# A change to a kernel

A Trainium2 kernel in Tile for eight cores. Each change is traced through the code before it is run; then its result is given, and at the end why.

## The inputs

From the reference program:

~~~python
kernel_name = 'mk_vit_tower_d1_tok_img2048_r4_a6f3b7'
~~~

The reference program's inputs, by name, type and shape, before any split over the cores:

~~~text
x: bfloat16 [16, 192, 64, 2]
L0_tok_log_dt: bfloat16 [192]
L0_tok_B_ri: bfloat16 [192, 64, 2]
L0_tok_inv_A_real: bfloat16 [192, 64]
L0_tok_A_imag: bfloat16 [192, 64]
L0_attn_weight_qkv: bfloat16 [3072, 512]
L0_attn_weight_proj: bfloat16 [512, 2048]
L0_ffn_router_weight: bfloat16 [64, 512]
L0_ffn_router_bias: bfloat16 [64]
L0_ffn_expert_bias: bfloat16 [64, 512]
~~~

## The kernel

This version passes the check below.

~~~python
import math
from contextlib import ExitStack
import ml_dtypes
import numpy as np
from concourse import mybir
from concourse.kernels.custom_comms.mesh import tile_mesh_alltoall_device, tile_mesh_allgather_device
F32 = mybir.dt.float32
I32 = mybir.dt.int32
I16 = mybir.dt.int16
BF16 = mybir.dt.bfloat16
ACT = mybir.ActivationFunctionType
ALU = mybir.AluOpType
AX = mybir.AxisListType
NCORE = 8
B, H, N, L = 16, 192, 64, 512
HL = H // NCORE
CB = B // NCORE
TOK = CB * H
NA = L // 128
NH, NKV, D = 16, 4, 128
E_ = 64
GROUPS = [list(range(8))]
TWO_PI = 2.0 * math.pi
SIN_SCALE = TWO_PI * (1.0 - 1e-6) / 65536.0
NEG = -1.0e30
EPS = 1e-5
def input_shard_spec():
    ax = ("core_a", "core_b", "hbm")
    return {
        "x": (None, ax, None, None),
        "L0_tok_log_dt": (ax,),
        "L0_tok_B_ri": (ax, None, None),
        "L0_tok_inv_A_real": (ax, None),
        "L0_tok_A_imag": (ax, None),
        "L0_attn_weight_qkv": (ax, None),
        "L0_attn_weight_proj": (None, ax),
    }
NW = HL * 128
NG = 2 * HL * NA
B1, B0 = 8, 16
HM = 16
NM = HM * (B1 + B0)
ND = (HL - HM) * 128
KF, KR = 100, 56
MAGIC = 12582912.0
MAGIC_TURN = MAGIC * 65536.0
def _tables():
    bf = ml_dtypes.bfloat16
    df = np.zeros((KF, NW + NG), np.float32)
    dr = np.zeros((KR, NM + NG + ND), np.float32)
    for h in range(HL):
        for piece in range(3):
            row = 32 * piece + h
            df[row, NG + h * 128 : NG + (h + 1) * 128] = np.arange(128) - 64
            for g in range(2):
                o = g * HL * NA + h * NA
                df[row, o : o + NA] = 128.0 * np.arange(NA) + 64
        for piece in range(2):
            row = 32 * piece + h
            if h < HM:
                dr[row, h * B1 : (h + 1) * B1] = B0 * np.arange(B1)
                o = HM * B1 + h * B0
                dr[row, o : o + B0] = np.arange(B0)
            else:
                o = NM + NG + (h - HM) * 128
                dr[row, o : o + 128] = np.arange(128)
            for g in range(2):
                o = g * HL * NA + h * NA
                dr[row, NM + o : NM + o + NA] = 128.0 * np.arange(NA)
    df[96, NG:] = 1.0
    df[97, : HL * NA] = 1.0
    df[98, HL * NA : NG] = 1.0
    df[99, NG:] = 1.0
    off = np.zeros((128, 128), np.float32)
    q = 16384.0
    off[96, 0::2] = q
    off[97, 0::2], off[97, 1::2] = q, -q
    off[98, :] = 2 * q
    off[99] = MAGIC
    swap = np.zeros((128, 128), np.float32)
    swap[np.arange(128), np.arange(128) ^ 1] = 1.0
    ident = np.eye(128, dtype=np.float32)
    i = np.arange(128)
    mask0 = np.where(i[None, :] <= i[:, None], 0.0, NEG)
    mask1 = np.where(np.arange(64)[None, :] <= (i % 64)[:, None], 0.0, NEG)
    consts = np.concatenate([ident, off, swap, mask0, mask1], axis=1)
    return df.astype(bf), dr.astype(bf), consts.astype(bf)
def kernel(tc, ins, outs):
    nc = tc.nc
    out = outs[0]
    df_np, dr_np, consts_np = _tables()
    df_d = nc.inline_tensor(df_np)
    dr_d = nc.inline_tensor(dr_np)
    consts_d = nc.inline_tensor(consts_np)
    x, log_dt, B_ri = ins["x"], ins["L0_tok_log_dt"], ins["L0_tok_B_ri"]
    invA, A_im = ins["L0_tok_inv_A_real"], ins["L0_tok_A_imag"]
    wqkv, wproj = ins["L0_attn_weight_qkv"], ins["L0_attn_weight_proj"]
    wr, rb, eb = ins["L0_ffn_router_weight"], ins["L0_ffn_router_bias"], ins["L0_ffn_expert_bias"]
    V, G, A, T = nc.vector, nc.gpsimd, nc.scalar, nc.tensor
    with ExitStack() as st:
        const = st.enter_context(tc.tile_pool(name="const", bufs=1))
        big = st.enter_context(tc.tile_pool(name="big", bufs=1))
        psum = st.enter_context(tc.psum_pool(name="psum", bufs=1))
        ssm_cm = tc.tile_pool(name="ssm", bufs=1)
        ssm = ssm_cm.__enter__()
        def ps(shape, dt, tag, name):
            return psum.tile(shape, dt, tag=tag, bufs={"q": 3, "s": 2, "t": 1, "o": 2}[tag], name=name)
        aim_b = ssm.tile([HL, N], BF16, name="aim_b")
        inv_b = ssm.tile([HL, N], BF16, name="inv_b")
        ldt_b = ssm.tile([HL, 1], BF16, name="ldt_b")
        bri = ssm.tile([HL, N, 2], BF16, name="bri")
        cst = const.tile([128, 576], BF16, name="cst")
        df = ssm.tile([KF, NW + NG], BF16, name="df")
        dr = ssm.tile([KR, NM + NG + ND], BF16, name="dr")
        xin = ssm.tile([128, 3, N * 2], BF16, name="xin")
        wq_nat = ssm.tile([128, 3, 512], BF16, name="wq_nat")
        wp_nat = const.tile([128, 4, 256], BF16, name="wp_nat")
        wr_nat = const.tile([E_, 512], BF16, name="wr_nat")
        rb_t = const.tile([1, E_], BF16, name="rb_t")
        eb_t = const.tile([E_ + 1, 512], BF16, name="eb_t")
        nc.sync.dma_start(out=inv_b[:], in_=invA[:, :])
        A.dma_start(out=ldt_b[:], in_=log_dt[:].unsqueeze(1))
        nc.sync.dma_start(out=aim_b[:], in_=A_im[:, :])
        A.dma_start(out=cst[:, 0:256], in_=consts_d[:, 0:256])
        nc.sync.dma_start(out=dr[:], in_=dr_d[:, :])
        A.dma_start(out=bri[:], in_=B_ri[:, :, :])
        nc.sync.dma_start(out=df[:, 0:1216], in_=df_d[:, 0:1216])
        nc.sync.dma_start(out=wq_nat[:], in_=wqkv[:, :].rearrange("(j p) f -> p j f", p=128))
        nc.sync.dma_start(
            out=xin[:],
            in_=x[:, :, :, :].rearrange("c h n r -> (c h) (n r)").rearrange("(j p) f -> p j f", p=128),
        )
        nc.sync.dma_start(out=df[:, 1216:], in_=df_d[:, 1216:])
        nc.sync.dma_start(out=cst[:, 256:], in_=consts_d[:, 256:])
        nc.sync.dma_start(out=wp_nat[:], in_=wproj[:, :].rearrange("(m p) e -> p m e", p=128))
        nc.sync.dma_start(out=wr_nat[:], in_=wr[:, :])
        nc.sync.dma_start(out=rb_t[:], in_=rb[:].unsqueeze(0))
        nc.sync.dma_start(out=eb_t[0:E_], in_=eb[:, :])
        ident = cst[:, 0:128]
        swap = cst[:, 256:384]
        mask0 = cst[:, 384:512]
        mask1 = cst[:, 512:576]
        epst = const.tile([128, 1], F32, name="epst")
        G.memset(epst[:], EPS)
        lr = ssm.tile([KR, 128], BF16, name="lr")
        G.memset(lr[:], 0.0)
        onesd = const.tile([128, 128], BF16, name="onesd")
        G.memset(onesd[:], 1.0 / L)
        ones = const.tile([1, 128], BF16, name="ones")
        G.memset(ones[:], 1.0)
        order = tc.manual_schedule(
            engines={mybir.EngineType.PE, mybir.EngineType.DVE, mybir.EngineType.Activation, mybir.EngineType.Pool}
        )
        order.__enter__()
        warm = ssm.tile([1, 1], F32, name="warm")
        A.activation(warm[:], epst[0:1], ACT.Exp)
        P2 = [HL, N, 2]
        def flat(t):
            return t.rearrange("h n r -> h (n r)")
        def two(ap):
            return ap.unsqueeze(2).broadcast_to(P2)
        dt = ssm.tile([HL, 1], F32, name="dt")
        A.activation(dt[:], ldt_b[:], ACT.Exp)
        eA = ssm.tile(P2, F32, name="eA")
        A.activation(eA[:], two(inv_b[:]), ACT.Exp)
        par = ssm.tile([HL, 5, N, 2], BF16, name="par")
        V.tensor_copy(par[:, 0], ldt_b[:].unsqueeze(2).broadcast_to(P2))
        V.tensor_copy(par[:, 1], two(inv_b[:]))
        V.tensor_copy(par[:, 2, :, 0], aim_b[:])
        V.tensor_scalar(par[:, 2, :, 1], aim_b[:], -1.0, None, op0=ALU.mult)
        lf = ssm.tile([128, 128], BF16, name="lf")
        V.tensor_copy(lf[:], cst[:, 128:256])
        f, fr, re = (ssm.tile(P2, F32, name=n) for n in ("f", "fr", "re"))
        V.tensor_scalar(re[:], eA[:], dt[:], -1.0, op0=ALU.mult, op1=ALU.mult)
        V.tensor_scalar(f[:], two(aim_b[:]), dt[:], 65536.0 / TWO_PI, op0=ALU.mult, op1=ALU.mult)
        rrem = ssm.tile(P2, F32, name="rrem")
        G.tensor_copy(lr[0:HL], flat(re[:]))
        G.tensor_tensor(flat(rrem[:]), flat(re[:]), lr[0:HL], op=ALU.subtract)
        G.tensor_copy(lr[32 : 32 + HL], flat(rrem[:]))
        G.tensor_copy(par[:, 3], two(bri[:, :, 0]))
        G.tensor_copy(par[:, 4, :, 0], bri[:, :, 1])
        G.tensor_scalar(par[:, 4, :, 1], bri[:, :, 1], -1.0, 1.0, op0=ALU.mult, op1=ALU.mult)
        V.tensor_scalar(fr[:], f[:], MAGIC_TURN, MAGIC_TURN, op0=ALU.add, op1=ALU.subtract)
        V.tensor_tensor(fr[:], f[:], fr[:], op=ALU.subtract)
        rem = fr
        for piece in range(3):
            view = lf[32 * piece : 32 * piece + HL, :]
            V.tensor_copy(view, flat(rem[:]))
            if piece < 2:
                nxt = ssm.tile(P2, F32, name=f"rem{piece}")
                V.tensor_tensor(flat(nxt[:]), flat(rem[:]), view, op=ALU.subtract)
                rem = nxt
        prT = ps([128, 5, HL], BF16, "o", "prT")
        for j in range(5):
            T.transpose(prT[:, j], flat(par[:, j]), ident[:HL, :HL])
        def small(name, k=1, dtp=F32):
            return ssm.tile([128, k, HL] if k > 1 else [128, HL], dtp, name=name)
        dtT, eAT, pT = small("dtT"), small("eAT"), small("pT", 3)
        A.activation(dtT[:], prT[:, 0], ACT.Exp)
        A.activation(eAT[:], prT[:, 1], ACT.Exp)
        V.tensor_copy(pT[:], prT[:, 2:5])
        aimT, bT = pT[:, 0], pT[:, 1:3]
        yi = small("yi", 2, I32)
        reT = small("reT")
        V.tensor_tensor(reT[:], eAT[:], dtT[:], op=ALU.mult)
        V.scalar_tensor_tensor(yi[:, 0], aimT, 65536.0 / TWO_PI, dtT[:], op0=ALU.mult, op1=ALU.mult)
        V.scalar_tensor_tensor(yi[:, 1], aimT, 32768.0 / TWO_PI, dtT[:], op0=ALU.mult, op1=ALU.mult)
        th = small("th")
        A.activation(th[:], reT[:], ACT.Tanh, scale=-0.5)
        den, a2 = small("den"), small("a2")
        G.tensor_tensor(den[:], eAT[:], eAT[:], op=ALU.mult)
        G.tensor_tensor(a2[:], aimT, aimT, op=ALU.mult)
        G.tensor_tensor(den[:], den[:], a2[:], op=ALU.add)
        mm = ssm.tile([128, NM], F32, name="mm")
        gmag = ssm.tile([128, NG], F32, name="gmag")
        mag = ssm.tile([128, HL, B1, B0], BF16, name="mag")
        magf = mag[:].rearrange("p h b c -> p (h b c)")
        for o, n, dst in (
            (0, NM, mm[:]),
            (NM, NG, gmag[:]),
            (NM + NG, 512, magf[:, HM * 128 : HM * 128 + 512]),
            (NM + NG + 512, 512, magf[:, HM * 128 + 512 :]),
        ):
            pr = ps([128, 512], F32, "q", "pr")
            T.matmul(pr[:, :n], lr[:], dr[:, o : o + n], start=True, stop=True)
            A.activation(dst, pr[:, :n], ACT.Exp)
        m1 = mm[:, 0 : HM * B1].rearrange("p (h b) -> p h b", h=HM)
        m0 = mm[:, HM * B1 :].rearrange("p (h b) -> p h b", h=HM)
        for i in range(4):
            hs = slice(4 * i, 4 * i + 4)
            G.tensor_tensor(
                mag[:, hs],
                m1[:, hs].unsqueeze(3).broadcast_to([128, 4, B1, B0]),
                m0[:, hs].unsqueeze(2).broadcast_to([128, 4, B1, B0]),
                op=ALU.mult,
            )
        def low16(ap):
            return ap.bitcast(I16)[..., ::2]
        sn = ssm.tile([128, NW], BF16, name="sn")
        wst = ssm.tile([128, NW], BF16, name="wst")
        def phase(o, n):
            pf = ps([128, 512], F32, "s", "pf")
            T.matmul(pf[:, :n], lf[0:KF, :], df[:, o : o + n], start=True, stop=True)
            return pf
        def sine(i):
            pf = phase(NG + i * 512, 512)
            A.activation(sn[:, i * 512 : (i + 1) * 512], low16(pf[:]), ACT.Sin, scale=SIN_SCALE)
        def weight(eng, i):
            s = slice(i * 512, (i + 1) * 512)
            eng.tensor_tensor(wst[:, s], magf[:, s], sn[:, s], op=ALU.mult)
        pfg = phase(0, NG)
        ti = ssm.tile([128, NG], I32, name="ti")
        V.tensor_copy(ti[:], pfg[:, :NG])
        A.preload_act_table(ACT.Sin)
        syh = small("syh", 2)
        A.activation(
            syh[:].rearrange("p k h -> p (k h)"),
            low16(yi[:].rearrange("p k h -> p (k h)")),
            ACT.Sin,
            scale=SIN_SCALE,
        )
        gsin = ssm.tile([128, NG], F32, name="gsin")
        A.activation(gsin[:], low16(ti[:]), ACT.Sin, scale=SIN_SCALE)
        sine(0)
        wq_mine = ssm.tile([128, NA, 384], BF16, name="wq_mine")
        for half in range(2):
            tp = ps([128, 2, 512], BF16, "t", "tp")
            for k in range(2):
                for j in range(3):
                    a = half * 2 + k
                    T.transpose(tp[:, k, j * 128 : (j + 1) * 128], wq_nat[:, j, a * 128 : (a + 1) * 128], ident)
            V.tensor_copy(wq_mine[:, half * 2 : half * 2 + 2], tp[:, :, 0:384])
        wqT = big.tile([128, NCORE, NA, 384], BF16, name="wqT")
        tile_mesh_allgather_device(
            tc,
            wqT[:].rearrange("p r a e -> p r (a e)"),
            wq_mine[:].rearrange("p a e -> p (a e)"),
            "R p f -> S p R f",
            replica_groups=GROUPS,
        )
        sine(1)
        cT = [ssm.tile([128, B, HL], BF16, name=f"cs{r}") for r in range(2)]
        ct = ps([128, 3, 128], BF16, "o", "ct")
        for j in range(3):
            T.transpose(ct[:, j, :], xin[:, j], ident)
        A.copy(cT[0][:].rearrange("p c h -> p (c h)"), ct[:].rearrange("p j q -> p (j q)"))
        weight(G, 0)
        weight(G, 1)
        ct1 = ps([128, B, HL], F32, "o", "ct1")
        T.matmul(ct1[:], swap, cT[0][:], start=True, stop=True)
        for i in range(2, 6):
            sine(i)
            if i == 3:
                A.copy(cT[1][:], ct1[:])
        A.preload_act_table_set("natural_log_exp_and_others")
        p, s2, t0 = small("p"), small("s2"), small("t0")
        sy, sh = syh[:, 0], syh[:, 1]
        V.tensor_scalar(p[:], th[:], 1.0, None, op0=ALU.add)
        V.scalar_tensor_tensor(den[:], th[:], 1.0, den[:], op0=ALU.subtract, op1=ALU.mult)
        V.reciprocal(den[:], den[:])
        def b2(ap):
            return ap.unsqueeze(1).broadcast_to([128, 2, HL])
        e1 = small("e1", 2)
        ma, mb, pp, bb, qq = small("ma", 2), small("mb", 2), small("pp", 2), small("bb", 2), small("qq", 2)
        V.scalar_tensor_tensor(bb[:], bT, 2.0, b2(den[:]), op0=ALU.mult, op1=ALU.mult)
        V.scalar_tensor_tensor(s2[:], sh, 2.0, sh, op0=ALU.mult, op1=ALU.mult)
        V.tensor_tensor(e1[:, 1], p[:], sy, op=ALU.mult)
        V.tensor_tensor(t0[:], s2[:], p[:], op=ALU.mult)
        gs = ssm.tile([128, 2, HL, NA], F32, name="gs")
        V.tensor_tensor(gs[:].rearrange("p g h a -> p (g h a)"), gmag[:], gsin[:], op=ALU.mult)
        V.scalar_tensor_tensor(e1[:, 0], th[:], 2.0, t0[:], op0=ALU.mult, op1=ALU.subtract)
        V.tensor_tensor(ma[:], e1[:], b2(eAT[:]), op=ALU.mult)
        V.tensor_tensor(mb[:], e1[:], b2(aimT), op=ALU.mult)
        V.tensor_tensor(pp[:, 0], ma[:, 0], mb[:, 1], op=ALU.subtract)
        V.tensor_tensor(pp[:, 1], mb[:, 0], ma[:, 1], op=ALU.add)
        V.tensor_tensor(ma[:], pp[:], b2(bb[:, 0]), op=ALU.mult)
        V.tensor_tensor(mb[:], pp[:], b2(bb[:, 1]), op=ALU.mult)
        V.tensor_tensor(qq[:, 0], ma[:, 0], mb[:, 1], op=ALU.subtract)
        V.tensor_tensor(qq[:, 1], mb[:, 0], ma[:, 1], op=ALU.add)
        xr = ssm.tile([128, 2, HL, NA], F32, name="xr")
        xi = ssm.tile([128, 2, HL, NA], F32, name="xi")
        g12 = ssm.tile([128, 2, HL, NA], F32, name="g12")
        for dst, k in ((xr, 0), (xi, 1)):
            V.tensor_tensor(
                dst[:],
                gs[:],
                qq[:, k].unsqueeze(1).unsqueeze(3).broadcast_to([128, 2, HL, NA]),
                op=ALU.mult,
            )
        V.tensor_tensor(g12[:, 0], xr[:, 0], xi[:, 1], op=ALU.add)
        V.tensor_tensor(g12[:, 1], xr[:, 1], xi[:, 0], op=ALU.subtract)
        u = ssm.tile([128, 2, HL, NA, B], BF16, name="u")
        def outer(eng, hg, r):
            hs = slice(hg * 8, hg * 8 + 8)
            cv = cT[r][:, :, hs].rearrange("p c h -> p h c").unsqueeze(2).broadcast_to([128, 8, NA, B])
            gv = g12[:, r, hs].unsqueeze(3).broadcast_to([128, 8, NA, B])
            eng.tensor_tensor(u[:, r, hs], cv, gv, op=ALU.mult)
        snd_h = big.tile([128, B, NA, HL], BF16, name="snd_h")
        snd_x = big.tile([128, B, NA, HL], BF16, name="snd_x")
        sq = ssm.tile([128, 3, B, NA, 8], BF16, name="sq")
        def ssm_heads(hg):
            kp = ps([128, 8, NA, B], F32, "o", "kp")
            for h8 in range(8):
                h = hg * 8 + h8
                for r in range(2):
                    T.matmul(
                        kp[:, h8].rearrange("p a c -> p (a c)"),
                        wst[:, h * 128 : (h + 1) * 128],
                        u[:, r, h].rearrange("p a c -> p (a c)"),
                        start=r == 0,
                        stop=r == 1,
                    )
            hv = snd_h[:, :, :, hg * 8 : hg * 8 + 8]
            A.copy(hv.rearrange("p c a h -> p a c h"), kp[:].rearrange("p h a c -> p a c h"))
            if hg < 2:
                A.activation(sq[:, hg].rearrange("p c a h -> p a c h"), kp[:].rearrange("p h a c -> p a c h"), ACT.Square)
            else:
                V.tensor_tensor(sq[:, hg], hv, hv, op=ALU.mult)
            return hv
        def norm_stats(hg, hv):
            stt = ps([128, 2, B, 8], F32, "q", "stt")
            for k, src in enumerate((hv, sq[:, hg])):
                for a in range(NA):
                    T.matmul(stt[:, k], onesd[:], src[:, :, a], start=a == 0, stop=a == NA - 1)
            m2, mub, var, rstd = (
                ssm.tile([128, B, 8], d, tag=n, bufs=2, name=n) for n, d in (("m2", F32), ("mub", BF16), ("var", F32), ("rstd", BF16))
            )
            A.activation(m2[:], stt[:, 0], ACT.Square)
            V.tensor_copy(mub[:], stt[:, 0])
            V.tensor_tensor(var[:], stt[:, 1], m2[:], op=ALU.subtract)
            A.activation(var[:], var[:], ACT.Ln, bias=epst[:])
            A.activation(rstd[:], var[:], ACT.Exp, scale=-0.5)
            xv = snd_x[:, :, :, hg * 8 : hg * 8 + 8]
            V.tensor_tensor(xv, hv, mub[:].unsqueeze(2).broadcast_to([128, B, NA, 8]), op=ALU.subtract)
            return xv, rstd
        def normalise(xv, rstd):
            V.tensor_tensor(xv, xv, rstd[:].unsqueeze(2).broadcast_to([128, B, NA, 8]), op=ALU.mult)
        outer(V, 0, 0)
        outer(G, 0, 1)
        outer(G, 2, 0)
        weight(V, 2)
        outer(V, 1, 0)
        outer(V, 1, 1)
        weight(V, 3)
        h0 = ssm_heads(0)
        outer(V, 2, 1)
        weight(V, 4)
        weight(V, 5)
        h1 = ssm_heads(1)
        n0 = norm_stats(0, h0)
        normalise(*n0)
        h2 = ssm_heads(2)
        n1 = norm_stats(1, h1)
        normalise(*n1)
        n2 = norm_stats(2, h2)
        normalise(*n2)
        G.memset(eb_t[E_ : E_ + 1], 1.0)
        zero = const.tile([128, 3 * E_], BF16, name="zero")
        G.memset(zero[:], 0.0)
        pb, p1s = [[], []], []
        for i in range(2):
            for c in range(CB):
                t = const.tile([128, 4, 64], BF16, name=f"pb{c}{i}")
                G.memset(t[:], 0.0)
                pb[c].append(t)
        for g in range(NKV):
            t = const.tile([128, 2, CB, 192], BF16, name=f"p1_{g}")
            G.memset(t[:, :, 1, 0:64], 0.0)
            p1s.append(t)
        rx = big.tile([128, NCORE, CB, NA, HL], BF16, name="rx")
        rh = big.tile([128, NCORE, CB, NA, HL], BF16, name="rh")
        for src, dst in ((snd_x, rx), (snd_h, rh)):
            tile_mesh_alltoall_device(
                tc,
                dst[:].rearrange("p s c a h -> p s (c a h)"),
                src[:].rearrange("p (s c) a h -> p s (c a h)", c=CB),
                replica_groups=GROUPS,
            )
        wp_mine = big.tile([128, 2, 576], BF16, name="wp_mine")
        tp = ps([128, 2, 512], BF16, "t", "tp2")
        for k in range(2):
            for m in range(4):
                T.transpose(tp[:, k, m * 128 : (m + 1) * 128], wp_nat[:, m, k * 128 : (k + 1) * 128], ident)
        V.tensor_copy(wp_mine[:, :, 0:512], tp[:])
        wsum = const.tile([E_, 1], F32, name="wsum")
        V.tensor_reduce(wsum[:], wr_nat[:], axis=AX.X, op=ALU.add)
        wrc = const.tile([E_, 512], BF16, name="wrc")
        V.tensor_scalar(wsum[:], wsum[:], -1.0 / L, None, op0=ALU.mult)
        V.tensor_scalar(wrc[:], wr_nat[:], wsum[:], None, op0=ALU.add)
        wrT = const.tile([128, NA, E_], BF16, name="wrT")
        tp = ps([128, NA, E_], BF16, "t", "tp3")
        for a in range(NA):
            T.transpose(tp[:, a, :], wrc[:, a * 128 : (a + 1) * 128], ident[:E_, :E_])
        V.tensor_copy(wrT[:], tp[:])
        rp = ps([128, 2, E_], F32, "o", "rp")
        for k in range(2):
            for m in range(4):
                T.matmul(rp[:, k], wp_nat[:, m, k * 128 : (k + 1) * 128], wrT[:, m], start=m == 0, stop=m == 3)
        A.copy(wp_mine[:, :, 512:576], rp[:])
        rbp = ps([128, E_], F32, "o", "rbp")
        T.matmul(rbp[:], ones[:], rb_t[:], start=True, stop=True)
        rbb = const.tile([128, E_], F32, name="rbb")
        A.copy(rbb[:], rbp[:])
        wpT = big.tile([128, NCORE, 2, 576], BF16, name="wpT")
        tile_mesh_allgather_device(
            tc,
            wpT[:].rearrange("p r k e -> p r (k e)"),
            wp_mine[:].rearrange("p k e -> p (k e)"),
            "R p f -> S p R f",
            replica_groups=GROUPS,
        )
        ssm_cm.__exit__(None, None, None)
        sb = st.enter_context(tc.tile_pool(name="sb", bufs=2, reuse_waits="tile"))
        xT = big.tile([128, NA, TOK], BF16, name="xT")
        hT = big.tile([128, NA, TOK], BF16, name="hT")
        def by_token(dst, src):
            for o, n, c, r, h in ((0, 192, 0, 0, 0), (256, 120, 1, 0, 0), (376, 8, 1, 5, 0), (192, 16, 1, 5, 8), (208, 48, 1, 6, 0)):
                if n < HL:
                    G.tensor_copy(dst[:, :, o : o + n], src[:, r, c, :, h : h + n])
                else:
                    G.tensor_copy(
                        dst[:, :, o : o + n].rearrange("p a (r h) -> p a r h", h=HL),
                        src[:, r : r + n // HL, c].rearrange("p r a h -> p a r h"),
                    )
        scale = 1.0 / math.sqrt(D)
        oT = big.tile([128, NH, TOK], BF16, name="oT")
        vs = []
        def project_v():
            for t in range(3):
                vp = ps([128, NKV, D], F32, "q", "vp")
                for a in range(NA):
                    T.matmul(vp[:], xT[:, a, t * 128 : (t + 1) * 128], wqT[:, 1::2, a, 256:384], start=a == 0, stop=a == NA - 1)
                vt = const.tile([128, NKV, D], BF16, name=f"v{t}")
                A.copy(vt[:], vp[:])
                vs.append(vt)
        qkv = []
        for g in range(NKV):
            q0 = const.tile([128, 4, CB, 128], BF16, name=f"q0_{g}")
            q1 = const.tile([128, CB, 4, 64], BF16, name=f"q1_{g}")
            kt = const.tile([128, TOK], BF16, name=f"kt_{g}")
            qkv.append((q0, q1, kt))
        def project(g, i):
            q0, q1, kt = qkv[g]
            blk = g * 6 + i
            pp = ps([128, TOK], F32, "q", "qkp")
            for a in range(NA):
                T.matmul(
                    pp[:].rearrange("p (c r h) -> p c r h", c=CB, r=NCORE),
                    wqT[:, blk // 3, a, (blk % 3) * 128 : (blk % 3 + 1) * 128],
                    rx[:, :, :, a].rearrange("p r c h -> p c r h"),
                    start=a == 0,
                    stop=a == NA - 1,
                )
            v = pp[:].rearrange("p (c s) -> p c s", c=CB)
            lo, hi = v[:, :, 0:128], v[:, :, 128:192]
            if i == 4:
                V.tensor_copy(kt[:].rearrange("p (k s) -> p k s", k=3)[:, 0:3:2], lo)
                A.copy(kt[:, 128:256].rearrange("p (c s) -> p c s", c=CB), hi)
            else:
                V.tensor_scalar(q0[:, i], lo, scale, None, op0=ALU.mult)
                A.mul(q1[:, :, i], hi, scale)
        class Soft:
            def __init__(self, g, c):
                self.g, self.c = g, c
                self.nm = sb.tile([128, 6], F32, tag="nm", bufs=3, name="nm")
                self.ss = sb.tile([128, 6], F32, tag="ss", bufs=3, name="ss")
                self.rs = sb.tile([128, 6], F32, tag="rs6", bufs=3, name="rs6")
                self.p0 = sb.tile([128, 4, 128], BF16, tag="p0", bufs=3, name="p0")
            def scores0(self):
                q0, _, kt = qkv[self.g]
                ko = self.c * 192 + (0 if self.c == 0 else 64)
                s0 = self.s0 = ps([128, 4, 128], F32, "s", "s0")
                T.matmul(s0[:], ident, mask0.unsqueeze(1).broadcast_to([128, 4, 128]), start=True, stop=False)
                for i in range(4):
                    T.matmul(s0[:, i], q0[:, i, self.c], kt[:, ko : ko + 128], start=False, stop=i == 3)
                V.tensor_reduce(self.nm[:, 0:4], s0[:], axis=AX.X, op=ALU.max, negate=True)
            def scores1(self):
                _, q1, kt = qkv[self.g]
                c = self.c
                mo = 128 if c == 0 else 0
                s1_ = self.s1 = ps([128, 2, 192], F32, "s", "s1_")
                T.matmul(
                    s1_[:, :, mo : mo + 64], ident, mask1.unsqueeze(1).broadcast_to([128, 2, 64]),
                    start=True, stop=False, skip_group_check=True,
                )
                for i in range(2):
                    T.matmul(
                        s1_[:, i], q1[:, c, 2 * i : 2 * i + 2].rearrange("p i s -> p (i s)"), kt[:, c * 192 : c * 192 + 192],
                        start=False, stop=i == 1, skip_group_check=True,
                    )
                V.tensor_reduce(self.nm[:, 4:6], s1_[:], axis=AX.X, op=ALU.max, negate=True)
            def exps0(self):
                for i in range(4):
                    A.activation(
                        self.p0[:, i], self.s0[:, i], ACT.Exp, bias=self.nm[:, i : i + 1], accum_out=self.ss[:, i : i + 1]
                    )
            def exps1(self):
                for i in range(2):
                    A.activation(
                        p1s[self.g][:, i, self.c], self.s1[:, i], ACT.Exp,
                        bias=self.nm[:, 4 + i : 5 + i], accum_out=self.ss[:, 4 + i : 5 + i],
                    )
            def scale0(self):
                p0, rs = self.p0, self.rs
                V.reciprocal(rs[:, 0:4], self.ss[:, 0:4])
                for i in range(4):
                    if i < 2:
                        V.tensor_scalar(p0[:, i], p0[:, i], rs[:, i : i + 1], None, op0=ALU.mult)
                    else:
                        G.tensor_scalar(p0[:, i], p0[:, i], rs[:, i : i + 1], 1.0, op0=ALU.mult, op1=ALU.mult)
            def scale1(self):
                p1, rs, c = p1s[self.g], self.rs, self.c
                V.reciprocal(rs[:, 4:6], self.ss[:, 4:6])
                V.tensor_scalar(p1[:, 0, c], p1[:, 0, c], rs[:, 4:5], None, op0=ALU.mult)
                G.tensor_scalar(p1[:, 1, c], p1[:, 1, c], rs[:, 5:6], 1.0, op0=ALU.mult, op1=ALU.mult)
        def transposed(sm, between=lambda: None):
            g, c = sm.g, sm.c
            p0, p1f = sm.p0, p1s[g][:].rearrange("p i c t -> p i (c t)")
            pt = ps([128, 1024], BF16, "t", "pt")
            for i in range(4):
                T.transpose(pt[:, i * 128 : (i + 1) * 128], p0[:, i], ident)
            ko = 0 if c == 0 else 256
            for i in range(2):
                T.transpose(pt[:, 512 + i * 128 : 640 + i * 128], p1f[:, i, ko : ko + 128], ident)
            for i in range(2):
                T.transpose(pt[:, 768 + i * 128 : 896 + i * 128], p1f[:, i, 128:256], ident)
            pts = sb.tile([128, 768], BF16, tag="pts", bufs=3, name="pts")
            V.tensor_copy(pts[:], pt[:, 0:768])
            between()
            rows = slice(64 * c, 64 * c + 64)
            A.copy(pb[c][g % 2][rows], pt[rows, 768:1024].rearrange("p (i s) -> p i s", i=4))
            return pts
        def values(g, c, pts):
            og = oT[:, 4 * g : 4 * g + 4]
            op = ps([128, 4, 128], F32, "o", "op")
            T.matmul(op[:].rearrange("p i s -> p (i s)"), vs[2 * c][:, g], pts[:, 0:512], start=True, stop=True)
            A.copy(og[:, :, 256 * c : 256 * c + 128], op[:])
            op1 = ps([128, 4, 64], F32, "o", "op1")
            T.matmul(op1[:], vs[1][:, g], pb[c][g % 2][:], start=True, stop=False)
            T.matmul(op1[:], vs[2 * c][:, g], pts[:, 512:768].rearrange("p (i s) -> p i s", i=4), start=False, stop=True)
            V.tensor_copy(og[:, :, 128 + 64 * c : 192 + 64 * c], op1[:])
        every_all = big.tile([128, 3, NCORE, 512], BF16, name="every_all")
        lgs = []
        accs = {}
        def proj(t, heads, first=False):
            ts = slice(t * 128, (t + 1) * 128)
            if first:
                if not lgs:
                    lgs.append(ps([128, 3, E_], F32, "q", "lg"))
                    T.matmul(lgs[0][:].rearrange("p t e -> p (t e)"), ident, zero[:], start=True, stop=False, skip_group_check=True)
                accs[t] = ps([128, 512], F32, "s" if t == 2 else "q", "acc")
            acc, lg = accs[t], lgs[0][:, t]
            if first:
                for a in range(NA):
                    T.matmul(lg, hT[:, a, ts], wrT[:, a], start=False, stop=False, skip_group_check=True)
                    T.matmul(acc[:, a * 128 : (a + 1) * 128], hT[:, a, ts], ident, start=a == 0, stop=False)
            for k in heads:
                T.matmul(acc[:], oT[:, k, ts], wpT[:, k // 2, k % 2, 0:512], start=False, stop=k == NH - 1)
                T.matmul(
                    lg, oT[:, k, ts], wpT[:, k // 2, k % 2, 512:576], start=False, stop=k == NH - 1, skip_group_check=True
                )
        def ffn(t):
            acc, lg = accs[t], lgs[0][:, t]
            w = lambda shape, name, dtp=F32: sb.tile(shape, dtp, tag=name, name=name)
            st6, mv, rs = w([128, 6], "st6"), w([128, 2], "mv"), w([128, 1], "rs")
            V.bn_stats(st6[:], acc[:])
            V.bn_aggr(mv[:], st6[:])
            A.activation(rs[:], mv[:, 1:2], ACT.Ln, bias=epst[:])
            A.activation(rs[:], rs[:], ACT.Exp, scale=-0.5)
            yield
            lo, t8 = w([128, E_], "lo"), w([128, 8], "t8")
            V.scalar_tensor_tensor(lo[:], lg, rs[:], rbb[:], op0=ALU.mult, op1=ALU.add)
            V.max(t8[:], lo[:])
            nmx, e, z, e8, sk = w([128, 1], "nmx"), w([128, E_], "e"), w([128, 1], "z"), w([128, 8], "e8"), w([128, 1], "sk")
            V.tensor_scalar(nmx[:], t8[:, 0:1], -1.0, None, op0=ALU.mult)
            A.activation(e[:], lo[:], ACT.Exp, bias=nmx[:], accum_out=z[:])
            A.activation(e8[:], t8[:], ACT.Exp, bias=nmx[:], accum_out=sk[:])
            mr = w([128, E_], "mr")
            V.match_replace(mr[:], t8[:], lo[:], -3.0e38)
            yield
            rz, rsS, al = w([128, 1], "rz"), w([128, 1], "rsS"), w([128, 1], "al")
            wf, wt = w([128, E_], "wf"), w([128, E_ + 1], "wt", BF16)
            V.reciprocal(rz[:], z[:])
            V.scalar_tensor_tensor(wf[:], mr[:], -2.9e38, e[:], op0=ALU.is_lt, op1=ALU.mult)
            V.tensor_scalar(wt[:, 0:E_], wf[:], rz[:], None, op0=ALU.mult)
            V.scalar_tensor_tensor(rsS[:], sk[:], rz[:], rs[:], op0=ALU.mult, op1=ALU.mult)
            V.scalar_tensor_tensor(wt[:, E_ : E_ + 1], rsS[:], -1.0, mv[:, 0:1], op0=ALU.mult, op1=ALU.mult)
            yield
            wp_ = ps([E_ + 1, 128], BF16, "t", "wp_")
            T.transpose(wp_[:], wt[:], ident)
            V.tensor_scalar(al[:], rsS[:], 1.0, None, op0=ALU.add)
            wT = w([E_ + 1, 128], "wT", BF16)
            V.tensor_copy(wT[:], wp_[:])
            pe = ps([128, 512], F32, "o", "pe")
            T.matmul(pe[:], wT[:], eb_t[:], start=True, stop=True)
            base = w([128, 512], "base")
            A.activation(base[:], acc[:], ACT.Copy, scale=al[:])
            yield
            mine = sb.tile([128, 512], BF16, tag="mine", bufs=3, name="mine")
            V.tensor_tensor(mine[:], pe[:], base[:], op=ALU.add)
            every = every_all[:, t]
            tile_mesh_allgather_device(tc, every, mine[:], "R p f -> S p R f", replica_groups=GROUPS)
            ov = out[:, :, :].rearrange("(r c) h l -> c h r l", c=CB)
            if t == 0:
                nc.sync.dma_start(out=ov[0, 0:128], in_=every)
            elif t == 2:
                nc.sync.dma_start(out=ov[1, 0:128], in_=every)
            else:
                nc.sync.dma_start(out=ov[0, 128:192], in_=every[0:64])
                nc.sync.dma_start(out=ov[1, 128:192], in_=every[64:128])
        def drain(gen):
            for _ in gen:
                pass
        by_token(xT, rx)
        for i in (4, 0, 1, 2, 3):
            project(0, i)
        def heads(t, a, b):
            return lambda: proj(t, range(a, b), first=a == 0)
        fill = [(lambda g=g, i=i: project(g, i)) for g in range(1, NKV) for i in (4, 0, 1, 2, 3)]
        fill += [heads(t, a, a + 3) for t in range(2) for a in (0, 3, 6, 9)]
        counts = [(2, 1), (2, 1), (1, 1), (2, 1), (1, 1), (2, 1), (2, 2), (2, 1)]
        def take(n):
            for _ in range(n):
                fill.pop(0)()
        units = [(g, c) for g in range(NKV) for c in range(CB)]
        sm = Soft(*units[0])
        sm.scores0()
        sm.scores1()
        sm.exps0()
        sm.exps1()
        for n, (g, c) in enumerate(units):
            last = n == len(units) - 1
            take(counts[n][0])
            sm.scale0()
            if not last:
                nxt = Soft(*units[n + 1])
                nxt.scores0()
            sm.scale1()
            if not last:
                nxt.scores1()
            if n == 0:
                project_v()
                by_token(hT, rh)
            if last:
                proj(0, range(12, 16))
                f0, f1, f2 = ffn(0), ffn(1), ffn(2)
            pts = transposed(sm, nxt.exps0 if not last else lambda: None)
            if not last:
                nxt.exps1()
            take(counts[n][1])
            if last:
                next(f0)
            values(g, c, pts)
            sm = nxt
        next(f0)
        proj(2, range(0, 6), first=True)
        next(f0)
        proj(1, range(12, 16))
        next(f0)
        proj(2, range(6, 12))
        next(f1)
        drain(f0)
        next(f1)
        next(f1)
        proj(2, range(12, 16))
        next(f1)
        next(f2)
        drain(f1)
        drain(f2)
        order.__exit__(None, None, None)
~~~

## The check

Each version is built for the chip and then run in the instruction-level simulator with its race detector on. The run must end, and the outputs must be finite and agree with the reference within bounds. A version can fail by a data race, a semaphore race, a deadlock, NaN or inf, wrong values, a read of memory that it has not written, or a refusal by the build. The simulator fills memory that was never written with NaN and refuses most reads of bytes that still belong to an earlier tile. Tile gives a tile its slot at its first write; tiles of one tag take their slots in the order in which the code first writes them, while other ready work may be reordered; a deadlock over slots is found when the kernel is built.

## Change 1, to the kernel above

~~~diff
--- before.py
+++ after.py
@@ -104,7 +104,7 @@
         ssm_cm = tc.tile_pool(name="ssm", bufs=1)
         ssm = ssm_cm.__enter__()
         def ps(shape, dt, tag, name):
-            return psum.tile(shape, dt, tag=tag, bufs={"q": 3, "s": 2, "t": 1, "o": 2}[tag], name=name)
+            return psum.tile(shape, dt, tag=tag, bufs={"q": 2, "s": 4, "t": 1, "o": 1}[tag], name=name)
         aim_b = ssm.tile([HL, N], BF16, name="aim_b")
         inv_b = ssm.tile([HL, N], BF16, name="inv_b")
         ldt_b = ssm.tile([HL, 1], BF16, name="ldt_b")
@@ -264,7 +264,7 @@
         sine(0)
         wq_mine = ssm.tile([128, NA, 384], BF16, name="wq_mine")
         for half in range(2):
-            tp = ps([128, 2, 512], BF16, "t", "tp")
+            tp = ps([128, 2, 512], BF16, "to"[half], "tp")
             for k in range(2):
                 for j in range(3):
                     a = half * 2 + k
@@ -286,7 +286,7 @@
         A.copy(cT[0][:].rearrange("p c h -> p (c h)"), ct[:].rearrange("p j q -> p (j q)"))
         weight(G, 0)
         weight(G, 1)
-        ct1 = ps([128, B, HL], F32, "o", "ct1")
+        ct1 = ps([128, B, HL], F32, "t", "ct1")
         T.matmul(ct1[:], swap, cT[0][:], start=True, stop=True)
         for i in range(2, 6):
             sine(i)
@@ -339,7 +339,7 @@
         snd_x = big.tile([128, B, NA, HL], BF16, name="snd_x")
         sq = ssm.tile([128, 3, B, NA, 8], BF16, name="sq")
         def ssm_heads(hg):
-            kp = ps([128, 8, NA, B], F32, "o", "kp")
+            kp = ps([128, 8, NA, B], F32, "s", "kp")
             for h8 in range(8):
                 h = hg * 8 + h8
                 for r in range(2):
@@ -437,7 +437,7 @@
             for m in range(4):
                 T.matmul(rp[:, k], wp_nat[:, m, k * 128 : (k + 1) * 128], wrT[:, m], start=m == 0, stop=m == 3)
         A.copy(wp_mine[:, :, 512:576], rp[:])
-        rbp = ps([128, E_], F32, "o", "rbp")
+        rbp = ps([128, E_], F32, "q", "rbp")
         T.matmul(rbp[:], ones[:], rb_t[:], start=True, stop=True)
         rbb = const.tile([128, E_], F32, name="rbb")
         A.copy(rbb[:], rbp[:])
@@ -575,7 +575,7 @@
             op = ps([128, 4, 128], F32, "o", "op")
             T.matmul(op[:].rearrange("p i s -> p (i s)"), vs[2 * c][:, g], pts[:, 0:512], start=True, stop=True)
             A.copy(og[:, :, 256 * c : 256 * c + 128], op[:])
-            op1 = ps([128, 4, 64], F32, "o", "op1")
+            op1 = ps([128, 4, 64], F32, "t", "op1")
             T.matmul(op1[:], vs[1][:, g], pb[c][g % 2][:], start=True, stop=False)
             T.matmul(op1[:], vs[2 * c][:, g], pts[:, 512:768].rearrange("p (i s) -> p i s", i=4), start=False, stop=True)
             V.tensor_copy(og[:, :, 128 + 64 * c : 192 + 64 * c], op1[:])
@@ -588,7 +588,7 @@
                 if not lgs:
                     lgs.append(ps([128, 3, E_], F32, "q", "lg"))
                     T.matmul(lgs[0][:].rearrange("p t e -> p (t e)"), ident, zero[:], start=True, stop=False, skip_group_check=True)
-                accs[t] = ps([128, 512], F32, "s" if t == 2 else "q", "acc")
+                accs[t] = ps([128, 512], F32, "s" if t else "q", "acc")
             acc, lg = accs[t], lgs[0][:, t]
             if first:
                 for a in range(NA):
@@ -658,7 +658,7 @@
             return lambda: proj(t, range(a, b), first=a == 0)
         fill = [(lambda g=g, i=i: project(g, i)) for g in range(1, NKV) for i in (4, 0, 1, 2, 3)]
         fill += [heads(t, a, a + 3) for t in range(2) for a in (0, 3, 6, 9)]
-        counts = [(2, 1), (2, 1), (1, 1), (2, 1), (1, 1), (2, 1), (2, 2), (2, 1)]
+        counts = [(3, 2), (1, 1), (2, 1), (1, 1), (2, 1), (1, 1), (2, 1), (2, 1)]
         def take(n):
             for _ in range(n):
                 fill.pop(0)()
@@ -670,17 +670,15 @@
         sm.exps1()
         for n, (g, c) in enumerate(units):
             last = n == len(units) - 1
-            take(counts[n][0])
-            sm.scale0()
             if not last:
                 nxt = Soft(*units[n + 1])
                 nxt.scores0()
+                nxt.scores1()
+            take(counts[n][0])
+            sm.scale0()
             sm.scale1()
-            if not last:
-                nxt.scores1()
             if n == 0:
                 project_v()
-                by_token(hT, rh)
             if last:
                 proj(0, range(12, 16))
                 f0, f1, f2 = ffn(0), ffn(1), ffn(2)
@@ -691,6 +689,8 @@
             if last:
                 next(f0)
             values(g, c, pts)
+            if n == 1:
+                by_token(hT, rh)
             sm = nxt
         next(f0)
         proj(2, range(0, 6), first=True)
~~~

### Trace

1. Hunks in order.
 - `ps`: PSUM bufs go from q3/s2/t1/o2 to q2/s4/t1/o1.
 - `tp` in the wq loop: half 0 in `t`, half 1 in `o`.
 - `ct1` goes from `o` to `t`.
 - `kp` goes from `o` to `s`.
 - `rbp` goes from `o` to `q`.
 - `op1` goes from `o` to `t`.
 - `acc` for t=1 goes from `q` to `s`.
 - `counts` has new pairs.
 - The unit loop runs `nxt.scores0` and `nxt.scores1` before `take` and `sm.scale0`.
 - `by_token(hT, rh)` moves from n=0 to after `values` at n=1.

2. Space. 2+4+1+1 = 8 slots. Among the largest tiles are `kp` [8,4,16] F32 = 2048 B, `pt` 1024 BF16 = 2048 B, `tp` 2·512 BF16 = 2048 B and `acc` 512 F32 = 2048 B. Each is exactly one bank or less. The Trainium skill's PSUM page gives 8 banks of 2 KiB per partition, so the pool fits with nothing spare.

3. Method for slots. `manual_schedule` names PE, DVE, Activation and Pool, so those engines are taken to follow code order. A slot cycle then needs a tile whose first write stands in the code before the last read of the tile it must displace. Each tag is walked for that pattern.

4. Tag `o`, one slot: prT, tp(half 1), ct, rp, op ×8, pe ×3.
 - prT is read by two `A.activation` and `V.tensor_copy(pT...)`, all before the wq loop.
 - tp(half 1) is read by `V.tensor_copy(wq_mine...)` before ct's transposes.
 - ct is read by `A.copy(cT[0]...)`, long before rp. rp is read by `A.copy(wp_mine...)`.
 - Each op is read by the `A.copy(og...)` on the next line.
 - pe is the suspect, because it outlives a yield: it is written in stage 4 and read by `V.tensor_tensor(mine[:], pe[:], base[:]...)` in stage 5. Tail order: f0 reaches stage 4 at the `next(f0)` after `proj(1, range(12, 16))`; `drain(f0)` comes before the fourth `next(f1)`. f1's pe is then read in `drain(f1)`, which stands before `drain(f2)`, where f2's pe is written. At most one is live.

5. Tag `t`, one slot: tp(half 0), ct1, tp2, tp3, then pt and op1 alternating, then wp_ ×3.
 - ct1 follows the V copy of half 0. Its reader `A.copy(cT[1]...)` at i==3 precedes tp2.
 - tp2 is read by V before tp3, and tp3 by `V.tensor_copy(wrT...)`.
 - Does op1 need a slot while pt is still read? pt's readers are `V.tensor_copy(pts...)` and `A.copy(pb[c][g % 2][rows], pt[rows, ...])`, both inside `transposed`, which returns before `values`. The A copy sits behind `between()` = `nxt.exps0`, whose inputs are nxt's s0 and nm, now written at the top of the iteration.
 - op1 is freed by the V copy that ends `values`, before the next pt. Each wp_ is read by `V.tensor_copy(wT...)` in its own stage.

6. Tag `q`, two slots: pr ×4, stt ×3, rbp, pp, vp, lg, acc0. lg and acc0 are held to the tail and fill both slots, so a later `q` tile that PE first writes before `proj(0, range(12, 16))` would hang. lg is made by heads(0,0,3), which is fill index 15. All 15 projects are indices 0..14, vp is made at n=0, and rbp is before attention. acc1 and acc2 take `"s" if t else "q"`. No `q` tile follows acc0.

7. Tag `s`, four slots: pfg, six pf, kp ×3, then score tiles, acc1, acc2.
 - pfg is read by V and each pf by A in the same call; kp's readers stand inside `ssm_heads`.
 - First trip: u0 takes two, and at n=0 u1 takes two. exps of u0 are already issued before the loop.
 - n=1: u2 needs u0's two, already read.
 - n=6: u7 takes the slots freed by u5. acc1 (index 19) comes after `nxt.exps0` and `nxt.exps1` of u7, and u6's tiles were read at n=5. Free slots exist.
 - acc2 is made after the loop, with every score tile read. No circular wait.

8. Counts. Cumulative: n=0: 5, n=1: 7, n=2: 10, n=3: 12, n=4: 15, n=5: 17, n=6: 20, n=7: 23. The list holds 15+8 = 23, so no empty pop and nothing left over.

9. Do the earlier scores read q0, q1 or kt before their projection? At n=1 nxt is (1,0), needing 5 projects: 5 by the end of n=0. At n=3 nxt is (2,0), needing 10: exactly 10 by the end of n=2. At n=5 nxt is (3,0), needing 15: exactly 15 by the end of n=4. Each is met with no margin, and in code order the write precedes the read.

10. Do the heads fills read unwritten oT?
 - Index 15 (heads 0–2) and 16 (3–5) run at n=5; groups 0 and 1 finished by n=3.
 - Indices 17, 18 (heads 6–11) run at n=6 first; group 2 finished in `values` at n=5.
 - Index 19 (t=1, heads 0–2) runs at n=6, 20 and 21 (heads 3–8) at n=7 first, 22 (heads 9–11) at n=7 second. All of these were written by n=5.
 - `proj(0, range(12, 16))` needs tokens 0..127 of group 3, which (3,0) wrote at n=6 with c=0. `proj(1, range(12, 16))` comes after the loop.

11. hT. Its first reader is heads(0,0,3) at n=5. The moved `by_token(hT, rh)` at n=1 fills columns 0..383 (192+16+48+120+8) before that. GpSimd touches SBUF only. Its neighbours there are the scale multiplies, on other tiles.

12. p1s sharing. `transposed` for c=0 reads columns 128:256, which include c=1's first 64, zeroed by memset. `nxt.exps1` writes c=1 still after `transposed`. Of nxt's calls, only scores, which write PSUM and nm, moved earlier. nm has 3 buffers and at most two units are live, so the earlier write displaces only a finished unit.

13. Accumulation bits. The skill's PSUM page says a first matmul clears the whole bank's bits. lg, acc0, acc1 and acc2 each own a bank, so no other group's start falls inside them. op1's pair is contiguous on PE, with the first matmul covering all 256 columns. s1_ keeps its mask matmul first, then overwrites or adds. Values do not change.

14. Weighing. No slot cycle, early read or bank overlap was found. The riskiest access is the scores of (3,0) at n=5 reading group 3's q and kt, closed by the count reaching 15 at the end of n=4. Next is the single `o` slot for pe, closed by `drain(f0)` before f1's stage 4. Slot behaviour of the builder beyond code order is the remaining doubt. The forecast is that the version should pass.

Verdict before the run: it passes the check (chance of passing: 91 in 100).

### Result

The version passed the check.

## Why change 1 passed

A near version read memory that it had not written, or went out of bounds:

~~~text
concourse.bass_interp.WorkerFailure: Worker process crashed during simulation: 1 (exit code 1), 2 (exit code 1), 3 (exit code 1), 4 (exit code 1), 5 (exit code 1), 6 (exit code 1), 7 (exit code 1), 8 (exit code 1)
Worker 1 raised RuntimeError: Attempt to read data for sbuf tensor q0_1_543 (id: 106) accessed memory that's uninitialized
(The other workers' errors are in this exception's `raised`, and on stderr.)
~~~

From that version to this one:

~~~diff
--- before.py
+++ after.py
@@ -659,5 +659,5 @@
         fill = [(lambda g=g, i=i: project(g, i)) for g in range(1, NKV) for i in (4, 0, 1, 2, 3)]
         fill += [heads(t, a, a + 3) for t in range(2) for a in (0, 3, 6, 9)]
-        counts = [(2, 1), (2, 1), (1, 1), (2, 1), (1, 1), (2, 1), (2, 2), (2, 1)]
+        counts = [(3, 2), (1, 1), (2, 1), (1, 1), (2, 1), (1, 1), (2, 1), (2, 1)]
         def take(n):
             for _ in range(n):
~~~

The place most easily broken is the score read moved ahead of `take(counts[n][0])`. `nxt.scores0()` reads `q0[:, i, self.c]` for i = 0 to 3, which for groups 1 to 3 are written only by `project(g, i)` calls popped from `fill`. At n=1, `nxt` is unit (1, 0), so all five group 1 projections must be popped by the end of n=0.

The line that keeps it right is `counts = [(3, 2), (1, 1), (2, 1), ...]`. Its running totals 5, 7, 10, 12, 15 meet the needs of 5, 10 and 15 at n=1, 3 and 5 exactly.

The near version differs only there. With `(2, 1)` first, three calls had run: i = 4, 0, 1. That wrote `kt_1` and slices 0 and 1 of `q0_1`; likely the matmul on slice 2 made the read. The message names `q0_1_543` as uninitialized, which agrees.

The old list served the kernel before the change because its takes ran before `nxt.scores0()`: at n=1 the total was 3 + 2 = 5. The rule, from the check's text and the message, is that the part of a tile that a matmul reads must be written before the read.

The slot moves close too: after `lg` and acc0 fill both `q` slots no `q` tile follows, and one `pe` is live at a time.

The trace in hindsight. The forecast was right. Step 9 decided it: 5, 10 and 15 projections are needed by n=1, n=3 and n=5, and the recounted totals match. Step 14 ranks (3, 0) as riskiest; the near version failed earlier, at group 1, by the same mechanism, and step 9 had closed that as well. 

Step 3 took `manual_schedule` to mean code order on the named engines, which is the builder's behaviour and not printed. The pass settles the doubt about slots for this build and in the simulator; it settles nothing about the chip, on which the check does not run it.

To carry over. When a read is moved ahead of a step that pops producers from a work list, recount the running total of pops at each moved read, starting with the first unit that needs them.
